# Four-layer macaron transformer with varied attention and feed-forward blocks, fp32

A Trainium2 kernel in Tile, and a series of changes to it. Each change is traced through the code, then its result is given.

The kernel runs feed-forward and attention blocks over four sequences of 512 rows, with `x`, its normalised copy `y` and the transposed `yT` kept in SBUF. In `l0_attn` one loop over `n` from -9 to `NT + 3` calls the functions of `stages` for sixteen tiles of 128 rows, each at its own lag, and those of `parts` once per sequence at a fixed step and place. `relative` writes products with `E` into the `qes` buffers, whose columns 32 to 63 hold `NEG`, and stores them to the DRAM tile `skews[b]`. `relative_by_key` loads them back with a row step of 1023, and `scores` adds them to the query-key products before the softmax. Recorded accesses to each tile order the engines, a tile's slot is freed after its last access, and work issued through `pin`, `mm_in_order` or `transpose_in_order` keeps its program order.

## The inputs

The reference program's inputs, by name, type and shape:

~~~text
L0_attn_x: float32 [4, 512, 128]
L0_attn_w_qkv: float32 [384, 128]
L0_attn_w_out: float32 [128, 128]
L0_attn_rel_emb: float32 [129, 8]
L0_ffn_input_patterns: float32 [1024, 128]
L0_ffn_process_input_weights: float32 [512, 1024]
L0_ffn_process_values: float32 [512, 64]
L0_ffn_output_input_weights: float32 [1024, 64]
L0_ffn_output_patterns: float32 [1024, 128]
L1_attn_Wq: float32 [128, 128]
L1_attn_Wk: float32 [128, 128]
L1_attn_Wv: float32 [128, 128]
L1_attn_Wo: float32 [128, 128]
L1_attn_Wb: float32 [128, 16]
L1_attn_bb: float32 [16]
L1_ffn_in_proj_w: float32 [384, 128]
L1_ffn_in_proj_b: float32 [384]
L1_ffn_out_proj_w: float32 [128, 128]
L1_ffn_out_proj_b: float32 [128]
L1_ffn_gate_w: float32 [8, 128]
L1_ffn_gate_b: float32 [8]
L1_ffn_expert_w: float32 [8, 128, 128]
L1_ffn_expert_b: float32 [8, 128]
L1_ffn_ln1_w: float32 [128]
L1_ffn_ln1_b: float32 [128]
L1_ffn_ln2_w: float32 [128]
L1_ffn_ln2_b: float32 [128]
L2_attn_Wqkv: float32 [384, 128]
L2_attn_Wout: float32 [128, 128]
L2_ffn_router_w: float32 [128, 8]
L2_ffn_router_b: float32 [8]
L2_ffn_w1: float32 [8, 128, 1024]
L2_ffn_b1: float32 [8, 1024]
L2_ffn_w2: float32 [8, 512, 128]
L2_ffn_b2: float32 [8, 128]
L3_attn_Wq: float32 [128, 128]
L3_attn_bq: float32 [128]
L3_attn_Wk: float32 [128, 128]
L3_attn_bk: float32 [128]
L3_attn_Wv: float32 [128, 128]
L3_attn_bv: float32 [128]
L3_attn_Wo: float32 [128, 128]
L3_attn_bo: float32 [128]
L3_ffn_wqkv: float32 [2, 128, 1536]
L3_ffn_q_scale: float32 [2, 64]
L3_ffn_k_scale: float32 [2, 64]
L3_ffn_wo: float32 [2, 512, 128]
L3_ffn_ln_g: float32 [2, 128]
L3_ffn_ln_b: float32 [2, 128]
L3_ffn_w1: float32 [2, 128, 682]
L3_ffn_b1: float32 [2, 682]
L3_ffn_w2: float32 [2, 341, 128]
L3_ffn_b2: float32 [2, 128]
~~~

## The kernel

This version passes the check below. Parts that the changes do not touch are left out, as marked.

~~~python
import math
from collections import deque
from contextlib import contextmanager
import numpy as np
import concourse.bass as bass
import concourse.tile as tile
from concourse import mybir
from concourse._compat import with_exitstack
from concourse.bass import ts
from concourse.masks import make_identity
F32, I32 = mybir.dt.float32, mybir.dt.int32
AF = mybir.ActivationFunctionType
ALU = mybir.AluOpType
AX = mybir.AxisListType
P = 128
B, S, D, H, HD = 4, 512, 128, 16, 8
NT = B * S // P
TB = S // P
NEG = -1.0e30
BIG = 3.0e38
GONE = -3.0e38
SC8 = 1.0 / math.sqrt(HD)
HID = int(D * 4 * 2 / 3)
HCH = [(0, 128), (128, 128), (256, HID - 256)]
KI, KP, KO = 128, 64, 128
SLOTS = NT + 7
# ... lines 27 to 32 left out
    def __call__(self, t, name):
        a, b = self.at[name]
        return t[:, a:b]
# ... lines 36 to 42 left out
CONST = Columns([
# ... lines 44 to 51 left out
WS = Columns([
# ... lines 53 to 71 left out
VEC = Columns([
# ... lines 73 to 76 left out
WA = max(W0.n, W3.n)
@with_exitstack
def tile_macaron(ctx, tc, x_in, const_in, vec_in, w0_in, ws_in, ws3_in, w2f_in, w3_in, out):
    nc = tc.nc
    pool = lambda name, **kw: tc.tile_pool(name=name, bufs=1, **kw)
# ... lines 82 to 84 left out
    @contextmanager
    def banks(name, **bufs):
        with pool(name, space=bass.MemoryType.PSUM) as p:
            psum["pool"], psum["bufs"] = p, bufs or {"s": 4, "t": 2, "m": 2}
            yield
    def bank(tag, name):
        n = 2 if tag in "kqd" else 1
        return psum["pool"].tile([P, n * 512], F32, tag=tag, name=name, bufs=psum["bufs"][tag])
    x = keep.tile([P, NT, D], F32, name="x")
    nc.sync.dma_start(x, x_in)
    cst = keep.tile([P, CONST.n], F32, name="cst")
    nc.scalar.dma_start(cst, const_in)
    w0 = keep.tile([P, WA], F32, tag="wa", name="w0")
    for a, b in ((W0.at["ip"][0], W0.at["ip"][1]), (W0.at["piw"][0], W0.at["op"][1]), (W0.at["wqkv"][0], W0.n)):
        nc.sync.dma_start(w0[:, a:b], w0_in[:, a:b])
    vec = keep.tile([P, VEC.n], F32, name="vec")
    nc.scalar.dma_start(vec, vec_in.partition_broadcast(P))
    ws3 = keep.tile([P, WS3.n], F32, name="ws3")
    nc.sync.dma_start(ws3, ws3_in)
    ident = keep.tile([P, P], F32, name="ident")
    make_identity(nc, ident)
    onesm = keep.tile([P, P], F32, name="onesm")
    nc.gpsimd.memset(onesm, 1.0 / D)
    ones = keep.tile([P, P], F32, name="ones")
    nc.gpsimd.memset(ones, 1.0)
    def const(name):
        return CONST(cst, name)
    CT, ST, causal, kmask, kmax = const("CT"), const("ST"), const("causal"), const("kmask"), const("kmax")
    y = keep.tile([P, NT, D], F32, name="y")
    yT = keep.tile([P, B, S], F32, name="yT")
# ... lines 115 to 122 left out
    def mm(dst, lhsT, rhs, start=True, stop=True):
        nc.tensor.matmul(dst, lhsT=lhsT, rhs=rhs, start=start, stop=stop)
    def transpose(dst, src):
        return nc.tensor.transpose(dst, src, ident[: src.shape[0], : src.shape[0]])
    def mm_in_order(dst, lhsT, rhs, start=True, stop=True):
        tc.keep_in_program_order(nc.tensor.matmul(dst, lhsT=lhsT, rhs=rhs, start=start, stop=stop))
    def transpose_in_order(dst, src):
        tc.keep_in_program_order(transpose(dst, src))
    def bcast(ap, n):
        return ap[:, :, None].to_broadcast([ap.shape[0], ap.shape[1], n])
    def rows(ap, n):
        return ap[:, None, :].to_broadcast([ap.shape[0], n, ap.shape[1]])
    def inverse_root(sb, dst, src, name, op, c, eng=None):
        n = src.shape[-1]
        v = sb.tile([P, 3, n], F32, tag=name, name=name, bufs=2)
# ... lines 138 to 151 left out
    def layernorm(sb, dst, src):
        st = sb.tile([P, NT, 6], F32, tag="ln_st", name="ln_st")
        mv = sb.tile([P, NT, 2], F32, tag="ln_mv", name="ln_mv")
# ... lines 155 to 157 left out
        r = sb.tile([P, NT], F32, tag="ln_r", name="ln_r")
# ... lines 159 to 171 left out
    def statistics(src, b, eng=None):
        st = keep.tile([P, TB, 6], F32, tag="ln_st", name="ln_st", bufs=2)
        mv = keep.tile([P, TB, 2], F32, tag="ln_mv", name="ln_mv", bufs=3)
        r = keep.tile([P, TB], F32, tag="ln_r", name="ln_r", bufs=3)
        for t in range(TB):
            nc.vector.bn_stats(st[:, t, :], src[:, b * TB + t, :])
            nc.vector.bn_aggr(mv[:, t, :], st[:, t, :])
        inverse_root(keep, r, mv[:, :, 1], "ir4", ALU.add, 1e-5, eng or nc.gpsimd)
        return mv, r
    def scaled(dst, src, b, stats):
        mv, r = stats
        for t in range(b * TB, b * TB + TB):
            i = t - b * TB
            nc.vector.tensor_scalar(dst[:, t, :], src[:, t, :], mv[:, i, 0:1], r[:, i : i + 1], ALU.subtract, ALU.mult)
    def normalize(dst, src, b, eng=None):
        scaled(dst, src, b, statistics(src, b, eng))
    def turn(b):
        pt = bank("m", "pt_y")
        for t in range(TB):
            transpose_in_order(pt[:, ts(t, P)], y[:, b * TB + t, :])
        nc.scalar.copy(yT[:, b, :], pt)
    clock, chains = [0], []
    def chain(b):
        parts = deque()
        chains.append([b, clock[0], parts])
        return lambda gap, f, products=True: parts.append((gap, f, products))
# ... lines 198 to 208 left out
    def leave_normed(b, spare, gap, eng=None):
        st = []
        spare(1, lambda: st.append(statistics(x, b, eng)), False)
        def scale():
            scaled(y, x, b, st[0])
            ready.add(b)
        spare(gap, scale, False)
        spare(gap, lambda: turn(b))
    ready = set()
    def finish_chains(b=None):
        for c in list(chains):
            while b in (None, c[0]) and c[2]:
                run(c)
    def take(b):
        finish_chains(b)
        if b in ready:
            ready.discard(b)
            return True
        return False
    def begin_sequence(b):
        if not take(b):
            normalize(y, x, b)
            turn(b)
# ... lines 232 to 239 left out
    def project_out(sb, o, rec, wo):
        ao = sb.tile([P, D], F32, tag="ao", name="ao", bufs=2)
# ... lines 242 to 249 left out
        aoT = sb.tile([P, P], F32, tag="aoT", name="aoT", bufs=2)
# ... lines 251 to 254 left out
    def softmax_heads(sb, s, n):
        m = s.shape[1]
        mx = sb.tile([P, m], F32, tag="sm_mx", name="sm_mx")
# ... lines 258 to 260 left out
        sm = sb.tile([P, m], F32, tag="sm_sm", name="sm_sm", bufs=2)
# ... lines 262 to 264 left out
    def softmax8(sb, lg):
        r = sb.tile([P, lg.shape[1]], F32, tag="s8", name="s8")
# ... lines 267 to 272 left out
    def first_max(sb, g, name):
        n = g.shape[1]
        m = sb.tile([P, n], F32, tag="fm", name="fm")
        oh = sb.tile([P, n, 8], F32, tag=name, name=name)
# ... lines 277 to 282 left out
    def l0_ffn(tag):
        with pool(tag) as sb:
            begin(sb)
            acc = sb.tile([P, 8, B], F32, name="acc")
            ip = W0(w0, "ip")
            for c in range(8):
                for b in range(B):
                    pa = bank("s", "pa")
                    mm(pa, ip[:, ts(c, P)], yT[:, b, :])
                    ga = sb.tile([P, S], F32, tag="ga", name="ga", bufs=2)
                    nc.scalar.activation(ga, pa, AF.Gelu, accum_out=acc[:, c, b : b + 1])
            def top(vals, n, k, name):
                w = sb.tile([B, n], F32, tag=f"w{n}", name=f"w_{name}")
                first = None
                for i in range(k // 8):
                    m8 = sb.tile([B, 8], F32, tag=f"m8{min(i, 1)}", name="m8", bufs=2)
                    nc.vector.max(m8, vals if i == 0 else w)
                    nc.vector.match_replace(w, m8, vals if i == 0 else w, GONE)
                    first = m8 if first is None else first
                return w, first
            def masked(w, vals, n, name, **kw):
                r = sb.tile([B, n], F32, tag=f"r{n}", name=name)
                nc.vector.scalar_tensor_tensor(r, w, GONE, vals, ALU.is_equal, ALU.mult, **kw)
                return r
            def columns(row, n, name):
# ... lines 308 to 310 left out
                r = sb.tile([P, n, B], F32, tag="cols", name=name, bufs=2)
                nc.vector.tensor_copy(r, pt[:, : n * B].rearrange("p (n b) -> p n b", b=B))
                return r
            ra = sb.tile([B, 1024], F32, tag="ra", name="ra")
# ... lines 315 to 325 left out
            pa = sb.tile([B, 512], F32, name="pact")
            nc.scalar.activation(pa, pp[:B, :], AF.Gelu)
            w, first = top(pa, 512, KP, "proc")
            nm = sb.tile([B, 1], F32, name="nm")
            nc.vector.tensor_scalar_mul(nm, first[:, 0:1], -1.0)
            ea = sb.tile([B, 512], F32, name="ea")
            nc.scalar.activation(ea, pa, AF.Exp, bias=nm)
            sm = sb.tile([B, 1], F32, name="sm")
# ... lines 334 to 336 left out
            pwT = columns(pw, 4, "pwT")
            pg = bank("m", "pg")
            pv = W0(w0, "pv").rearrange("p (c n) -> p c n", n=64)
            for c in range(4):
                mm(pg[:64, :B], pv[:, c, :], pwT[:, c, :], c == 0, c == 3)
            agg = sb.tile([64, B], F32, name="agg")
            nc.vector.tensor_copy(agg, pg[:64, :B])
            oa = sb.tile([B, 1024], F32, tag="ra", name="oa")
            oiw = W0(w0, "oiw")
# ... lines 346 to 355 left out
            o4 = sb.tile([B, D], F32, name="o4")
# ... lines 357 to 364 left out
    def l0_attn():
        pin = tc.keep_in_program_order
        with pool("l0a") as sb:
            wqkv, wo, E = W0(w0, "wqkv"), W0(w0, "wo"), W0(w0, "E")
            qes, v2s, kms = [], [], []
            for i in range(3):
                qes.append(sb.tile([P, H, 64], F32, name=f"qe{i}"))
                nc.gpsimd.memset(qes[i], NEG)
            for i in range(2):
                v2s.append(sb.tile([P, 16, 8, 2 * VW], F32, name=f"v2{i}"))
# ... lines 375 to 377 left out
                kms.append(sb.tile([P, 4, 32 + S], F32, name=f"km{i}"))
                nc.gpsimd.memset(kms[i][:, :, 0:32], 0.0)
            skews = []
            for b in range(B):
                skews.append(dram.tile([1, 32 + S * 1024], F32, tag=f"skew{b}", name=f"skew{b}"))
                nc.sync.dma_start(skews[b][:, 0:32], qes[0][0:1, 0, 32:64])
            stats, qT, steps, rel, ao, aoT = {}, {}, {}, {}, {}, {}
            def stat(b):
                stats[b] = None if take(b) else statistics(x, b, None if b else nc.vector)
            def scale(b):
                if stats[b]:
                    scaled(y, x, b, stats[b])
            def features(b):
                if stats[b]:
                    turn(b)
            def queries(b):
                pq = bank("m", "pq")
                mm_in_order(pq, wqkv[:, 0:128], yT[:, b, :])
                qT[b] = sb.tile([P, S], F32, tag="qT", name="qT", bufs=2)
                pin(nc.scalar.copy(qT[b], pq))
            def relative(n):
                b, t = n // TB, n % TB
                pe = bank("m", "pe")
                mm_in_order(pe, qT[b][:, ts(t, P)], E)
                qe, pe3 = qes[n % 3][:, :, 0:32], pe.rearrange("p (h o) -> p h o", o=32)
                if t == 0:
                    pin(nc.vector.tensor_add(qe, pe3, rows(const("m0o"), H)))
                else:
                    pin(nc.scalar.copy(qe, pe3))
                at = 32 + t * P * 1024
                nc.sync.dma_start(
                    skews[b][0, at : at + P * 1024].rearrange("(p n) -> p n", p=P), qes[n % 3].rearrange("p h o -> p (h o)")
                )
            def relative_by_key(n):
                b, t = n // TB, n % TB
                if n % 2 == 0:
                    rel[n // 2] = sb.tile([P, 2, 1024], F32, tag="rel", name="rel", bufs=3)
                flat = skews[b][0, 0:1]
                for c in range(4):
                    src = bass.AP(flat.tensor, flat.offset + 31 + (t * P + 32 * c) * 1024, [[1023, 32], [1, 1024]])
                    nc.sync.dma_start(rel[n // 2][32 * c : 32 * c + 32, n % 2, :], src)
            def keys(b):
                pk = bank("m", "pk")
                mm_in_order(pk, wqkv[:, 128:256], yT[:, b, :])
                for j in range(4):
                    to, mj = kms[b % 2][:, j, 32:], kmask[:, j : j + 1]
                    if j % 2:
                        pin(nc.scalar.activation(to, pk, AF.Copy, scale=mj))
                    else:
                        pin(nc.vector.tensor_scalar_mul(to, pk, mj))
            def values(b, n4):
                pv = bank("m", "pv")
                for i in range(4):
                    n = n4 * 4 + i
                    m = 64 if n else 32
                    for a in range(0, P, m):
                        k = max(32 * n - 32, 0)
                        mm_in_order(pv[a : a + m, ts(i, D)], yT[:, b, k : k + m], wqkv[:, 256:384])
                to = v2s[b % 2][:, ts(n4, 4), :, :].rearrange("p n g c -> p (n g) c")
                src = pv.rearrange("p (n g d) -> p n g d", g=2, d=HD)
                if n4 % 2:
                    for h in range(2):
                        pin(nc.scalar.copy(to[64 * h : 64 * h + 64, :, VW * h : VW * h + HD], src[64 * h : 64 * h + 64, :, h, :]))
                else:
                    a = const("pm2")
                    mask = bass.AP(a.tensor, a.offset, [list(a.ap[0]), [0, 32], [HD, 2], [1, HD]])
                    pin(nc.vector.tensor_mul(to.rearrange("p n (g c) -> p n g c", c=VW)[:, :, :, :HD], src, mask))
            def scores(n):
                if n % 2:
                    return
                b = n // TB
                pg = [bank("s", "pg0") for _ in range(4)]
                for t2 in range(2):
                    for c in range(4):
                        for g in range(4):
                            k = 32 * ((n % TB + t2) * 4 + c)
                            mm_in_order(
                                pg[g][32 * c : 32 * c + 32, ts(t2, 256)].rearrange("p (j k) -> p j k", k=64),
                                qT[b][32 * g : 32 * g + 32, k : k + 32], kms[b % 2][32 * g : 32 * g + 32, :, k : k + 64],
                            )
                s = sb.tile([P, 2, H, 64], F32, tag="s", name="s", bufs=3)
                for g in range(4):
                    pin(nc.vector.tensor_add(
                        s[:, :, ts(g, 4), :].rearrange("p t h k -> p t (h k)"),
                        pg[g].rearrange("p (t n) -> p t n", t=2), rel[n // 2][:, :, ts(g, 256)],
                    ))
                for i in range(2):
                    mx = sb.tile([P, H], F32, tag="mx", name="mx", bufs=3)
                    si = s[:, i, :, :]
                    pin(nc.vector.tensor_reduce(mx, si, AX.X, ALU.max))
                    nc.gpsimd.tensor_sub(si, si, bcast(mx, 64))
                    steps[n + i] = si
            def exponentials(n):
                pin(nc.scalar.activation(steps[n], steps[n], AF.Exp, scale=SC8))
            def turn_weights(n):
                s = steps[n].rearrange("p (a h) k -> p a (h k)", h=2)
                PT = sb.tile([P, 8, P], F32, tag="PT", name="PT", bufs=2)
                for half in range(2):
                    pt = bank("t", "pt0")
                    for i in range(4):
                        transpose_in_order(pt[:, ts(i, P)], s[:, 4 * half + i, :])
                    pin(nc.scalar.copy(PT[:, ts(half, 4), :].rearrange("p a b -> p (a b)"), pt))
                steps[n] = PT
            def with_values(n):
                b, t = n // TB, n % TB
                PT = steps.pop(n)
                po = bank("m", "po_l0")
                for hp in range(8):
                    for c in range(4):
                        mm_in_order(
                            po[32 * c : 32 * c + 32, ts(hp, 2 * VW)], PT[:, hp, ts(c, 32)], v2s[b % 2][:, t * 4 + c, hp, :]
                        )
                o = po[:, : H * VW].rearrange("p (h c) -> p h c", c=VW)
                rec = sb.tile([P, H], F32, tag="rec", name="rec", bufs=2)
                pin(nc.vector.reciprocal(rec, o[:, :, HD]))
                if t == 0:
                    ao[b] = sb.tile([P, TB, D], F32, tag="ao", name="ao", bufs=2)
                pin(nc.vector.tensor_mul(ao[b][:, t, :].rearrange("p (h d) -> p h d", d=HD), o[:, :, :HD], bcast(rec, HD)))
            def turn_sums(b):
                pt = bank("m", "pt_o")
                for t in range(TB):
                    transpose_in_order(pt[:, ts(t, P)], ao[b][:, t, :])
                aoT[b] = sb.tile([P, S], F32, tag="aoT", name="aoT", bufs=2)
                pin(nc.scalar.copy(aoT[b], pt))
            def output(b):
                po = bank("m", "po")
                for t in range(TB):
                    mm_in_order(po[:, ts(t, D)], aoT[b][:, ts(t, P)], wo)
                xb = x[:, ts(b, TB), :].rearrange("p t d -> p (t d)")
                pin(nc.vector.tensor_add(xb, po, xb))
                leave_normed(b, chain(b), 4)
            parts = [
                (stat, -9, 4), (scale, -8, 4), (features, -7, 4), (queries, -6, 4), (keys, -4, 4),
# ... lines 511 to 517 left out
            for n in range(-9, NT + 4):
                for place, (part, lag) in enumerate(stages):
                    if part and 0 <= n - lag < NT:
                        part(n - lag)
                    for f, at, when in parts:
                        b, rest = divmod(n - at, TB)
                        if place == when and not rest and 0 <= b < B:
                            f(b)
                    if n >= 0 or place == 0:
                        tick()
    def masked_keys(sb, src):
        km = sb.tile([P, 4, S], F32, tag="km", name="km", bufs=2)
        for j in range(4):
            mj = kmask[:, j : j + 1]
            if j % 2:
                nc.scalar.activation(km[:, j, :], src, AF.Identity, scale=mj)
            else:
                nc.vector.tensor_scalar_mul(km[:, j, :], src, mj)
        return km
    LEAD = 5
    VW = HD + 1
    MIX = dict(k=1, q=2, o=1, m=1)
    def marked_keys(sb, src, bias):
        km = sb.tile([P, 4, S], F32, tag="km", name="km", bufs=2)
        for j in range(4):
            mj, bj = kmask[:, j : j + 1], bias[:, j : j + 1]
            if j % 2:
                nc.scalar.activation(km[:, j, :], src, AF.Identity, scale=mj, bias=bj)
            else:
                nc.vector.tensor_scalar(km[:, j, :], src, mj, bj, ALU.mult, ALU.add)
        return km
    def attention_tiles(sb):
        vh, nm = [], []
        for i in range(2):
            v = sb.tile([P, TB, H * VW + 32 - VW], F32, tag=f"vh{i}", name=f"vh{i}")
            nc.gpsimd.memset(v, 1.0)
            vh.append(v)
            n = sb.tile([P, TB, P], F32, tag=f"nm{i}", name=f"nm{i}")
# ... lines 556 to 558 left out
    def values(vh, b, wv, bias):
        pv = bank("m", "pv")
        for t in range(TB):
            mm_in_order(pv[:, ts(t, D)], yT[:, b, ts(t, P)], wv)
        b3 = bass.AP(bias.tensor, bias.offset, [list(bias.ap[0]), [0, TB], [HD, H], [1, HD]])
        nc.vector.tensor_add(
            vh[:, :, : H * VW].rearrange("p t (h c) -> p t h c", c=VW)[:, :, :, :HD],
            pv.rearrange("p (t h d) -> p t h d", h=H, d=HD), b3,
        )
    def dense_attention(sb, prepare, finish, wo, masked):
        vhs, nms = attention_tiles(sb)
        seqs, units = {}, [(b, j) for b in range(B) for j in range(4)]
        n_steps = TB * len(units)
        qxs, PTs, pos, later = {}, {}, {}, {}
        order = [0, 3, 2, 1]
        def seq(b):
            if b not in seqs:
                seqs[b] = {"vh": vhs[b % 2], "ao": sb.tile([P, TB, D], F32, tag="ao", name="ao", bufs=2)}
            return seqs[b]
        def maxima(step, half):
            (b, j), qt = units[step // TB], order[step % TB]
            qT, km = seqs[b]["q"], seqs[b]["k"]
            nk = (qt + 1) * P if masked else S
            pq = bank("q", "pq_at")
# ... lines 583 to 594 left out
            for i in range(2):
                at = 64 * half + 32 * i + HD * (j ^ 1)
                s = sb.tile([P, S], F32, tag="s", name="s")
# ... lines 598 to 601 left out
        def queries(u):
            b, j = units[u]
            pm = bank("m", "pm_at")
            for qt in range(TB):
                transpose_in_order(pm[:, ts(qt, P)], nms[j % 2][:, qt, :])
            qx = sb.tile([P, S], F32, tag="qx", name="qx", bufs=2)
            nc.vector.tensor_add(qx, pm, seqs[b]["q"])
            qxs[u] = qx
        def scores(step, half):
            u, kt = step // TB, step % TB
            b, j = units[u]
            q0 = kt * P if masked else 0
            pk = bank("k", "pk_at").rearrange("p (i n) -> p i n", i=2)
            for i in range(2):
                g = half * 2 + i
                mm_in_order(
                    pk[:, i, q0:], seqs[b]["k"][32 * g : 32 * g + 32, j, ts(kt, P)], qxs[u][32 * g : 32 * g + 32, q0:]
                )
            return pk
        def weights(step, half, pk):
            q0 = step % TB * P if masked else 0
            PT = sb.tile([P, 2, S], F32, tag="PT", name="PT", bufs=4)
# ... lines 624 to 630 left out
        def with_values(step, half):
            u, kt = step // TB, step % TB
            b, j = units[u]
            q0 = kt * P if masked else 0
            if kt == 0 and half == 0:
                pos[u] = bank("o", "po_at")
            PT = PTs.pop((step, half))
            for i in range(2):
                g = half * 2 + i
                at = (4 * g + j) * VW
                mm_in_order(
                    pos[u][32 * g : 32 * g + 32, q0:], seqs[b]["vh"][:, kt, at : at + 32], PT[:, i, q0:],
                    kt == 0, kt == TB - 1,
                )
        def end(u):
# ... lines 646 to 651 left out
            rec = sb.tile([P, 16], F32, tag="rec", name="rec", bufs=2)
# ... lines 653 to 656 left out
        def output(b):
# ... lines 658 to 660 left out
            aoT = sb.tile([P, S], F32, tag="oT", name="aoT")
# ... lines 662 to 683 left out
        for n in range(-LEAD, n_steps + 5):
            for half in range(2):
# ... lines 686 to 690 left out
                if 1 <= n <= n_steps:
                    with_values(n - 1, half)
                    if half and n % TB == 0:
                        u = n // TB - 1
                        oTs[u] = sb.tile([P, S], F32, tag="oT", name="oT")
# ... lines 696 to 701 left out
    def l1_ffn(tag, xb):
        with pool(tag) as sb, banks(tag + "ps", **MIX):
            bq, bk = WS(ws, "1f_bq"), WS(ws, "1f_bk")
            bkm = sb.tile([P, 4], F32, name="bkm")
            nc.vector.scalar_tensor_tensor(bkm, kmask, bk, kmax, ALU.mult, ALU.add)
            def prepare(b, vh, seq):
                def norm():
                    seq["ready"] = take(b)
                    if not seq["ready"]:
                        seq["stats"] = statistics(x, b, nc.gpsimd if b else nc.vector)
                def scale():
                    if not seq["ready"]:
                        scaled(y, x, b, seq.pop("stats"))
                def features():
                    if not seq["ready"]:
                        turn(b)
                def rotate():
                    pw = bank("m", "pw")
                    mm_in_order(pw, const("perm"), yT[:, b, :])
                    seq["in"] = sb.tile([P, S], F32, tag="qin", name="qin")
                    t2 = sb.tile([P, S], F32, tag="s", name="t2")
# ... lines 723 to 725 left out
                def queries():
                    pq = bank("m", "pq1")
                    mm_in_order(pq, WS(ws, "1f_wq"), seq["in"])
                    seq["q"] = sb.tile([P, S], F32, tag="qT", name="qT", bufs=2)
                    nc.scalar.activation(seq["q"], pq, AF.Identity, bias=bq)
                def keys():
                    pk = bank("m", "pk1")
                    mm_in_order(pk, WS(ws, "1f_wk"), seq["in"])
                    kT = sb.tile([P, S], F32, tag="kT", name="kT")
                    nc.scalar.copy(kT, pk)
                    seq["k"] = marked_keys(sb, kT, bkm)
# ... lines 737 to 746 left out
    def l1_experts(sb, b):
# ... lines 748 to 751 left out
        def statistics_of_y():
            st["y"] = statistics(y, b, eng)
        def affine(n):
            scaled(y, y, b, st["y"])
            eng.tensor_mul(yb, yb, rows(VEC(vec, f"ln{n}w"), TB))
            eng.tensor_add(yb, yb, rows(VEC(vec, f"ln{n}b"), TB))
        def gates():
# ... lines 759 to 761 left out
            g = st["g"] = sb.tile([P, TB, 8], F32, tag="g", name="g", bufs=2)
            r = st["r"] = sb.tile([P, TB], F32, tag="s8", name="s8", bufs=2)
# ... lines 764 to 767 left out
        def choice():
# ... lines 769 to 773 left out
            g2 = sb.tile([P, TB, 8], F32, tag="g2", name="g2")
# ... lines 775 to 778 left out
        def turn_gates():
# ... lines 780 to 782 left out
            st["gT"] = sb.tile([8, S], F32, tag="gT", name="gT")
# ... lines 784 to 796 left out
        def residual():
            nc.vector.scalar_tensor_tensor(xb, yb, 0.5, xb, ALU.mult, ALU.add)
# ... lines 799 to 812 left out
    def l1_attn():
        with pool("l1a") as sb, banks("l1aps", d=2, m=3, o=1):
            w, wo = WS(ws, "1a_w"), WS(ws, "1a_wo")
            vms = []
            for i in range(2):
                vms.append(sb.tile([P, TB, 4, D], F32, name=f"vm{i}"))
                nc.gpsimd.memset(vms[i], 0.0)
            seqs, steps = {}, {}
            def project(n):
                b, t = n // TB, n % TB
                if t == 0:
                    begin_sequence(b)
                    seqs[b] = {
                        "qkv": sb.tile([P, TB, 400], F32, tag="qkv", name="qkv", bufs=2),
                        "sq": sb.tile([P, TB, 256], F32, tag="sq", name="sq"),
# ... lines 828 to 835 left out
            def scale(b):
                qkv, vm = seqs[b]["qkv"], vms[b % 2]
                rn = sb.tile([P, TB * 32], F32, tag="rn", name="rn")
                nc.vector.tensor_reduce(rn, seqs[b].pop("sq").rearrange("p t (h d) -> p (t h) d", d=HD), AX.X, ALU.add)
                inverse_root(sb, rn, rn, "ir128", ALU.max, 1e-24)
                beta = sb.tile([P, TB, H], F32, tag="beta", name="beta")
                nc.vector.tensor_add(beta, qkv[:, :, 384:400], rows(VEC(vec, "1a_bb"), TB))
                nc.scalar.activation(beta, beta, AF.Sigmoid)
                qk = qkv[:, :, 0:256].rearrange("p t (h d) -> p t h d", d=HD)
                r4 = rn.rearrange("p (t h) -> p t h", t=TB)[:, :, :, None].to_broadcast([P, TB, 32, HD])
                nc.vector.tensor_mul(qk, qk, r4)
                for t in range(TB):
                    a = vm[:, t, 0, 0:1]
                    to = bass.AP(a.tensor, a.offset, [list(a.ap[0]), [32, 4], [D + HD, 4], [1, HD]])
                    nc.vector.tensor_mul(
                        to, qkv[:, t, 256:384].rearrange("p (g j d) -> p g j d", g=4, j=4),
                        beta[:, t, :].rearrange("p (g j) -> p g j", g=4)[:, :, :, None].to_broadcast([P, 4, 4, HD]),
                    )
            def to_features(n):
# ... lines 855 to 859 left out
                qkT = sb.tile([P, 2, P], F32, tag="qkT", name="qkT", bufs=3)
                nc.scalar.copy(qkT.rearrange("p a b -> p (a b)"), pt[:, 0:256])
                qm = sb.tile([P, 4, P], F32, tag="qm", name="qm", bufs=2)
                nc.vector.tensor_tensor(qm, rows(qkT[:, 0, :], 4), bcast(kmask, P), ALU.mult)
                steps[n] = {"qkT": qkT, "qm": qm}
            def scores(n):
                qkT, qm = steps[n]["qkT"], steps[n].pop("qm")
                PT = sb.tile([P, H, P], F32, tag="PT", name="PT", bufs=2)
                for half in range(2):
                    pss = bank("d", "ps_1a")
                    for i in range(2):
                        g = 2 * half + i
                        mm_in_order(
                            pss[:, ts(i, 512)], qkT[32 * g : 32 * g + 32, 1, :],
                            qm[32 * g : 32 * g + 32].rearrange("p j l -> p (j l)"),
                        )
                    to = PT[:, ts(half, 8), :]
                    if half:
                        nc.scalar.copy(to.rearrange("p h l -> p (h l)"), pss)
                        nc.gpsimd.affine_select(
                            to, to, pattern=[[0, 8], [1, P]], base=0, channel_multiplier=-1, compare_op=ALU.is_ge, fill=0.0
                        )
                    else:
                        nc.vector.tensor_mul(to, pss.rearrange("p (h l) -> p h l", l=P), rows(const("m1"), 8))
                steps[n]["PT"] = PT
            def with_values(n):
                b, t = n // TB, n % TB
                vm, st = vms[b % 2], steps[n]
                po = bank("m", "po_1a")
                if t:
                    mm_in_order(po[:, :P], seqs[b]["state"], st["qkT"][:, 0, :], True, False)
                for j in range(4):
                    for g in range(4):
                        mm_in_order(
                            po[32 * g : 32 * g + 32, :P], vm[:, t, j, 32 * g : 32 * g + 32], st["PT"][:, 4 * g + j, :],
                            t == 0 and j == 0, j == 3,
                        )
                if t < TB - 1:
                    pst = bank("o", "pst")
                    a = vm[:, t, 0, 0:1]
                    v = bass.AP(a.tensor, a.offset, [list(a.ap[0]), [32, 4], [D + HD, 4], [1, HD]])
                    mm_in_order(pst[:, :D], seqs[b]["qkv"][:, t, 128:256], v)
                    new = sb.tile([P, P], F32, tag="state", name="state", bufs=2)
                    nc.vector.tensor_mul(new, pst[:, :D], const("bd8"))
                    if t:
                        nc.gpsimd.tensor_add(new, new, seqs[b]["state"])
                    seqs[b]["state"] = new
                oT = sb.tile([P, P], F32, tag="oT", name="oT", bufs=2)
                nc.scalar.copy(oT, po[:, :P])
                steps[n] = {"oT": oT}
# ... lines 910 to 924 left out
    def l2_ffn(tag):
        with pool(tag) as sb, banks(tag + "ps", d=2, t=2, m=2):
            begin(sb)
            yd = dram.tile([P * NT, D], F32, tag="yd", name="yd")
            od = dram.tile([P * NT + P, D], F32, tag="od", name="od")
            nc.sync.dma_start(yd.rearrange("(p t) d -> p t d", t=NT), y)
            g = sb.tile([P, NT, 8], F32, name="g")
# ... lines 932 to 937 left out
            cum = [sb.tile([P, NT, 8], F32, name=f"cum{i}") for i in range(2)]
# ... lines 939 to 944 left out
            before = sb.tile([P, NT, 8], F32, name="before")
# ... lines 946 to 951 left out
            ni = sb.tile([P, 8], I32, name="ni")
            nf, base, end = (sb.tile([P, 8], F32, name=n) for n in ("nf", "base", "end"))
# ... lines 954 to 956 left out
            tri = sb.tile([P, 8, 8], F32, name="tri")
# ... lines 958 to 960 left out
            past = sb.tile([P, SLOTS, 8], F32, name="past")
            nc.vector.tensor_tensor(past, bcast(const("iota")[:, :SLOTS], 8), rows(end, SLOTS), ALU.is_ge)
            es = sb.tile([P, SLOTS], F32, name="es")
            nc.vector.tensor_reduce(es, past, AX.X, ALU.add)
            ei = sb.tile([P, SLOTS], I32, name="ei")
            nc.vector.tensor_scalar_min(ei, es, 7.0)
            to = sb.tile([P, NT, 8], F32, name="to")
            nc.vector.scalar_tensor_tensor(to, rows(base, NT), float(P), pos[:, 0:128].rearrange("p (t e) -> p t e", e=8), ALU.mult, ALU.add)
            nc.vector.tensor_mul(to, to, oh)
            di, qi = sb.tile([P, NT], I32, name="di"), sb.tile([P, NT], I32, name="qi")
            df, slot, place = (sb.tile([P, NT], F32, name=n) for n in ("df", "slot", "place"))
# ... lines 972 to 977 left out
            in_place = sb.tile([P, NT, P], F32, name="in_place")
            in_slot = sb.tile([P, NT, SLOTS], F32, name="in_slot")
# ... lines 980 to 985 left out
            come, go = sb.tile([P, SLOTS], I32, name="come"), sb.tile([P, SLOTS], I32, name="go")
            none = sb.tile([P, SLOTS], F32, name="none")
# ... lines 988 to 991 left out
            def load(s):
                e = nc.values_load(ei[0:1, s : s + 1], engines=[mybir.EngineType.SP], min_val=0, max_val=7)
                w[s] = sb.tile([P, W2F.n], F32, tag="w", name="w", bufs=5)
                nc.sync.dma_start(w[s], w2f_in[bass.ds(e, 1), :, :].rearrange("e p n -> (e p) n"))
            def fetch(s):
                xg = sb.tile([P, D], F32, tag="xg", name="xg", bufs=4)
                nc.gpsimd.indirect_dma_start(xg, None, yd[:, :], bass.IndirectOffsetOnAxis(ap=come[:, s : s + 1], axis=0))
                xT[s] = xg
            def to_features(s):
                pt = bank("t", "pt_x")
                transpose_in_order(pt[:, :P], xT[s])
                xT[s] = sb.tile([P, P], F32, tag="xT", name="xT", bufs=3)
                nc.scalar.copy(xT[s], pt[:, :P])
            def hidden(s):
# ... lines 1006 to 1009 left out
                hT[s] = sb.tile([P, 4, P], F32, tag="hT", name="hT", bufs=3)
                for c in range(4):
                    sg = sb.tile([P, P], F32, tag="sg", name="sg", bufs=4)
# ... lines 1013 to 1015 left out
            def result(s):
# ... lines 1017 to 1020 left out
                o = sb.tile([P, D], F32, tag="o", name="o", bufs=4)
# ... lines 1022 to 1024 left out
            def send(s):
                nc.gpsimd.indirect_dma_start(od[:, :], bass.IndirectOffsetOnAxis(ap=go[:, s : s + 1], axis=0), out_rows.pop(s), None)
# ... lines 1027 to 1030 left out
            oall = sb.tile([P, NT, D], F32, name="oall")
            nc.sync.dma_start(oall, od[: P * NT, :].rearrange("(p t) d -> p t d", t=NT))
            nc.vector.scalar_tensor_tensor(x, oall, 0.5, x, ALU.mult, ALU.add)
    def l2_attn():
        with pool("l2a") as sb:
            begin(sb)
            for b in range(B):
                qk = []
                for n in "qk":
# ... lines 1040 to 1042 left out
                    t1 = sb.tile([P, S], F32, tag=f"t{n}", name="t1", bufs=2)
                    t2 = sb.tile([P, S], F32, tag="t2", name="t2")
# ... lines 1045 to 1050 left out
                v4 = sb.tile([P, 16, D], F32, tag="v4", name="v4")
# ... lines 1052 to 1060 left out
                s = sb.tile([P, TB, 512], F32, tag="s", name="s")
# ... lines 1062 to 1078 left out
                for t in range(TB):
# ... lines 1080 to 1082 left out
                    PT = sb.tile([P, 4, P], F32, tag="PT", name="PT", bufs=2)
# ... lines 1084 to 1091 left out
    def l3_attn():
        with pool("l3a") as sb:
            with banks("l3apa", **MIX):
                def prepare(b, vh, seq):
                    def first(n):
                        p1 = bank("m", "p1")
                        mm_in_order(p1, WS3(ws3, f"3a_{n}"), yT[:, b, :])
                        seq[n] = sb.tile([P, S], F32, tag=f"t{n}", name="t1", bufs=2)
                        nc.vector.scalar_tensor_tensor(seq[n], p1, WS3(ws3, f"3a_b{n}"), CT, ALU.add, ALU.mult)
                    def second(n):
                        p2 = bank("m", "p2")
                        mm_in_order(p2, WS3(ws3, f"3a_{n}s"), yT[:, b, :])
                        t2 = sb.tile([P, S], F32, tag="t2", name="t2", bufs=2)
# ... lines 1105 to 1119 left out
    def l3_ffn(w3, tag, first):
        with pool(tag) as sb, banks(tag + "ps", d=3, m=2):
# ... lines 1122 to 1125 left out
            def W(l, name):
                return W3(w3, f"{name}{l}")
            def tmp(name):
                return sb.tile([P, S], F32, tag="tmp", name=name, bufs=4)
            def act(*args, **kw):
                tc.keep_in_program_order(nc.scalar.activation(*args, **kw))
            def act_copy(dst, src):
                tc.keep_in_program_order(nc.scalar.copy(dst, src))
            def pair(name):
                return bank("d", name)
# ... lines 1136 to 1144 left out
            def open_unit(u):
# ... lines 1146 to 1148 left out
                hT = sb.tile([P, S], F32, tag="hT", name="hT", bufs=2)
                shift(hT, yT[:, b, :])
                kT = sb.tile([P, 4, 64 + S], F32, tag="kT", name="kT", bufs=2)
                nc.gpsimd.memset(kT[:, :, 0:64], 0.0)
                u_state[u] |= {"hT": hT, "kT": kT}
            def project(step):
# ... lines 1155 to 1162 left out
                sq = sb.tile([P, 16, 64], F32, tag="sq", name="sq")
                act(sq.rearrange("p h d -> p (h d)"), p, AF.Square)
                tab = W(l, "tab").rearrange("p (t f i d) -> p t f i d", t=TB, f=2, i=2)[:, t]
                t1 = sb.tile([P, 16, 64], F32, tag="t1", name="t1", bufs=3)
                t2 = sb.tile([P, 16, 64], F32, tag="t2", name="t2")
# ... lines 1168 to 1174 left out
                rn = sb.tile([P, 16], F32, tag="rn", name="rn", bufs=4)
# ... lines 1176 to 1179 left out
                v = sb.tile([P, S], F32, tag="v", name="v", bufs=7)
                act_copy(v, pv)
                vb = sb.tile([P, S], F32, tag="vb", name="vb", bufs=7)
# ... lines 1183 to 1188 left out
            def to_features(step):
# ... lines 1190 to 1197 left out
                qT = sb.tile([P, 4, P], F32, tag="qT", name="qT", bufs=3)
# ... lines 1199 to 1204 left out
            def weights(step):
# ... lines 1206 to 1217 left out
                s = sb.tile([P, 8, P], F32, tag="s", name="s", bufs=3)
                mask = const("m3") if t else const("m3f")
                nc.vector.tensor_tensor(s, ps.rearrange("p (h k) -> p h k", k=P), rows(mask, 8), ALU.add)
                nm = sb.tile([P, 8], F32, tag="nm", name="nm", bufs=3)
                nc.vector.tensor_reduce(nm, s, AX.X, ALU.max, negate=True)
                s_state[step] |= {"s": s, "nm": nm}
            def exponentials(step):
                s, nm = s_state[step]["s"], s_state[step].pop("nm")
                sm = sb.tile([P, 8], F32, tag="sm", name="sm", bufs=2)
                for i in range(8):
                    si = s[:, i, :]
                    act(si, si, AF.Exp, bias=nm[:, i : i + 1], accum_out=sm[:, i : i + 1])
                nc.vector.reciprocal(sm, sm)
                nc.gpsimd.tensor_mul(s, s, bcast(sm, P))
            def turn_weights(step):
                s = s_state[step].pop("s")
                pt = pair("pt3")
                for i in range(8):
                    transpose_in_order(pt[:, ts(i, P)], s[:, i, :])
                PT = sb.tile([P, 8, P], F32, tag="PT", name="PT", bufs=2)
                act_copy(PT.rearrange("p h n -> p (h n)"), pt)
                s_state[step]["PT"] = PT
            def with_values(step):
                u, t = step // TB, step % TB
                st = s_state[step]
                PT = st["PT"]
                po = bank("m", "po3")
                for fc in range(4):
                    for w, v in enumerate((st["vb"], st["v"])):
                        for r in range(2):
                            h = 2 * fc + r
                            mm_in_order(
                                po[64 * r : 64 * r + 64, fc * P + w * 64 : fc * P + w * 64 + 64],
                                v[:, ts(h, 64)], PT[:, r * 4 + fc, ts(w, 64)],
                            )
                if t == 0:
                    u_state[u]["oT"] = sb.tile([P, 4, S], F32, tag="oT", name="oT")
                nc.vector.tensor_copy(u_state[u]["oT"][:, :, ts(t, P)], po.rearrange("p (c n) -> p c n", n=P))
                s_state.pop(step - 1, None)
            def attended(u):
# ... lines 1258 to 1264 left out
                h2 = sb.tile([P, S], F32, tag="h2", name="h2", bufs=2)
# ... lines 1266 to 1275 left out
            def variance(u):
# ... lines 1277 to 1280 left out
                rs = sb.tile([P, TB], F32, tag="rs", name="rs", bufs=2)
# ... lines 1282 to 1284 left out
                nc.vector.scalar_tensor_tensor(
                    dg.rearrange("p (t n) -> p t n", n=P), rows(ident, TB), float(D), bcast(rs, P), ALU.mult, ALU.mult
                )
                u_state[u]["dg"] = dg
            def normed(u):
                l, b = units[u]
                h2 = u_state[u]["h2"]
                pb = bank("m", "pb3")
                mm_in_order(pb, onesm, u_state[u].pop("dg"))
                nc.vector.tensor_mul(h2, h2, pb)
                nc.vector.tensor_scalar(h2, h2, W(l, "lg"), W(l, "lb"), ALU.mult, ALU.add)
            def hidden(u, c):
                l, b = units[u]
                at, n = HCH[c]
                h2, w1 = u_state[u]["h2"], W(l, "w1")
                if c == 0:
                    u_state[u]["hh"] = sb.tile([P, 3, S], F32, tag="hh", name="hh")
                p = pair("pag")
                mm_in_order(p[:n, 0:512], w1[:, HID + at : HID + at + n], h2)
                mm_in_order(p[:n, 512:1024], w1[:, at : at + n], h2)
                ge = tmp("ge")
                act(ge[:n, :], p[:n, 0:512], AF.Gelu, bias=W(l, "b1g")[:n, c : c + 1])
# ... lines 1307 to 1309 left out
            def close_unit(u):
                l, b = units[u]
                hh = u_state[u]["hh"]
                w2 = W(l, "w2").rearrange("p (c n) -> p c n", n=D)
                z = yT[:, b, :]
                pz = bank("m", "pz2")
                for c, (_, n) in enumerate(HCH):
# ... lines 1317 to 1319 left out
            def leave(b):
                pt = bank("m", "pt_z")
                for t in range(TB):
                    transpose_in_order(pt[:, ts(t, P)], yT[:, b, ts(t, P)])
                xb = x[:, ts(b, TB), :].rearrange("p t d -> p (t d)")
                nc.vector.scalar_tensor_tensor(xb, pt, 0.5, xb, ALU.mult, ALU.add)
                if first:
                    leave_normed(b, chain(b), 4)
                else:
                    nc.sync.dma_start(out[:, ts(b, TB), :], x[:, ts(b, TB), :])
            if first:
                for l in range(2):
# ... lines 1332 to 1338 left out
            later = {}
            for u in range(len(units)):
                for f, after, place in parts:
                    later.setdefault((u * TB + after, place), []).append((f, u))
                later.setdefault((u * TB - 2, 0), []).append((norm_unit, u))
                later.setdefault((u * TB - 1, 0), []).append((open_unit, u))
            for n in range(-2, n_steps + 14):
                for place, (part, lag) in enumerate((
                    (project, 0), (exponentials, 4), (to_features, 2), (weights, 3), (turn_weights, 5), (with_values, 6)
                )):
                    for f, u in later.pop((n, place), ()):
                        f(u)
                    if 0 <= n - lag < n_steps:
# ... lines 1352 to 1354 left out
    with pool("ws") as wp:
        ws = wp.tile([P, WS.n], F32, name="ws")
        nc.sync.dma_start(ws, ws_in)
        with banks("ps0"):
            l0_ffn("l0f")
            l0_attn()
            l0_ffn("l0g")
        w3 = keep.tile([P, WA], F32, tag="wa", name="w3")
        nc.sync.dma_start(w3[:, : W3.n], w3_in)
        with pool("l1x") as xb:
            l1_ffn("l1f", xb)
            l1_attn()
            l1_ffn("l1g", xb)
            l2_ffn("l2f")
        with banks("ps2"):
            l2_attn()
        l2_ffn("l2g")
# ... lines 1372 to 1407 left out
def _rotary_tables():
# ... lines 1409 to 1415 left out
    power = (t - S // 2).astype(np.float64) / 32.0
    scale = base[None, :] ** power[:, None]
    scale = np.concatenate([scale, scale], -1)
    sign = np.where(np.arange(64) < 32, -1.0, 1.0)[None, :]
    c, s = np.cos(freqs), np.sin(freqs) * sign
    tabs = np.stack([8 * c * scale, c / scale, 8 * s * scale, s / scale], 1).astype(f)
    return tabs.reshape(TB, P, 256).transpose(1, 0, 2).reshape(P, TB * 256)
def _chunks(a):
    return a.reshape(-1, P, a.shape[1]).transpose(1, 0, 2)
def _layouts(d):
# ... lines 1426 to 1428 left out
    E = np.zeros((H, HD, H, 32), np.float32)
    for h in range(H):
        E[h, :, h, :] = d["L0_attn_rel_emb"][33:65].T
    w0 = W0.pack({
        "ip": d["L0_ffn_input_patterns"].T, "piw": _chunks(d["L0_ffn_process_input_weights"].T),
        "pv": _chunks(d["L0_ffn_process_values"]), "oiw": d["L0_ffn_output_input_weights"].T,
        "op": _chunks(d["L0_ffn_output_patterns"]), "wqkv": qkv0.T, "wo": d["L0_attn_w_out"].T,
        "E": E.reshape(D, H * 32),
    })
# ... lines 1438 to 1489 left out
def kernel(**inputs):
# ... lines 1491 to 1494 left out
    args = [
        nc.dram_tensor(n, a.shape, mybir.dt.from_np(a.dtype), kind="ExternalInput").ap() for n, a in arrays.items()
    ]
    args.append(nc.dram_tensor("out_0_dram", (P, NT, D), F32, kind="ExternalOutput").ap())
# ... lines 1499 to 1504 left out
~~~

## The check

Each version is built for the chip and then run in the instruction-level simulator with its race detector on. The run must end, and the outputs must be finite and agree with the reference within bounds. A version can fail by a data race (a PSUM bank conflict among them), a semaphore race, a deadlock, NaN or inf, wrong values, a read of memory that it has not written, or a refusal by the build. The simulator fills memory that was never written with NaN and refuses most reads of bytes that still belong to an earlier tile. Tile gives a tile its slot at its first write; tiles of one tag take their slots in the order in which the code first writes them, while other ready work may be reordered; a deadlock over slots is found when the kernel is built.

## Change 1, to the kernel above

~~~diff
--- before.py
+++ after.py
@@ -367,7 +367,7 @@
         with pool("l0a") as sb:
             wqkv, wo, E = W0(w0, "wqkv"), W0(w0, "wo"), W0(w0, "E")
             qes, v2s, kms = [], [], []
-            for i in range(3):
+            for i in range(2):
                 qes.append(sb.tile([P, H, 64], F32, name=f"qe{i}"))
                 nc.gpsimd.memset(qes[i], NEG)
             for i in range(2):
@@ -381,7 +381,7 @@
             for b in range(B):
                 skews.append(dram.tile([1, 32 + S * 1024], F32, tag=f"skew{b}", name=f"skew{b}"))
                 nc.sync.dma_start(skews[b][:, 0:32], qes[0][0:1, 0, 32:64])
-            stats, qT, steps, rel, ao, aoT = {}, {}, {}, {}, {}, {}
+            stats, twice, qT, steps, rel, ao, aoT = {}, {}, {}, {}, {}, {}, {}
             def stat(b):
                 stats[b] = None if take(b) else statistics(x, b, None if b else nc.vector)
             def scale(b):
@@ -390,6 +390,16 @@
             def features(b):
                 if stats[b]:
                     turn(b)
+            def repeated(b):
+                twice[b] = sb.tile([P, 16, P], F32, tag="twice", name="twice")
+                a = yT[:, b, 0:1]
+                for n, to in (([[0, 4], [1, 32]], twice[b][:, 0, :]), ([[32, 15], [0, 2], [1, 64]], twice[b][:, 1:, :])):
+                    src = bass.AP(a.tensor, a.offset, [list(a.ap[0])] + n)
+                    if len(n) == 2:
+                        to = to.rearrange("p (r k) -> p r k", k=32)
+                    else:
+                        to = to.rearrange("p n (r k) -> p n r k", k=64)
+                    pin(nc.scalar.copy(to, src))
             def queries(b):
                 pq = bank("m", "pq")
                 mm_in_order(pq, wqkv[:, 0:128], yT[:, b, :])
@@ -399,19 +409,19 @@
                 b, t = n // TB, n % TB
                 pe = bank("m", "pe")
                 mm_in_order(pe, qT[b][:, ts(t, P)], E)
-                qe, pe3 = qes[n % 3][:, :, 0:32], pe.rearrange("p (h o) -> p h o", o=32)
+                qe, pe3 = qes[n % 2][:, :, 0:32], pe.rearrange("p (h o) -> p h o", o=32)
                 if t == 0:
                     pin(nc.vector.tensor_add(qe, pe3, rows(const("m0o"), H)))
                 else:
                     pin(nc.scalar.copy(qe, pe3))
                 at = 32 + t * P * 1024
                 nc.sync.dma_start(
-                    skews[b][0, at : at + P * 1024].rearrange("(p n) -> p n", p=P), qes[n % 3].rearrange("p h o -> p (h o)")
+                    skews[b][0, at : at + P * 1024].rearrange("(p n) -> p n", p=P), qes[n % 2].rearrange("p h o -> p (h o)")
                 )
             def relative_by_key(n):
                 b, t = n // TB, n % TB
                 if n % 2 == 0:
-                    rel[n // 2] = sb.tile([P, 2, 1024], F32, tag="rel", name="rel", bufs=3)
+                    rel[n // 2] = sb.tile([P, 2, 1024], F32, tag="rel", name="rel", bufs=2)
                 flat = skews[b][0, 0:1]
                 for c in range(4):
                     src = bass.AP(flat.tensor, flat.offset + 31 + (t * P + 32 * c) * 1024, [[1023, 32], [1, 1024]])
@@ -428,11 +438,7 @@
             def values(b, n4):
                 pv = bank("m", "pv")
                 for i in range(4):
-                    n = n4 * 4 + i
-                    m = 64 if n else 32
-                    for a in range(0, P, m):
-                        k = max(32 * n - 32, 0)
-                        mm_in_order(pv[a : a + m, ts(i, D)], yT[:, b, k : k + m], wqkv[:, 256:384])
+                    mm_in_order(pv[:, ts(i, D)], twice[b][:, n4 * 4 + i, :], wqkv[:, 256:384])
                 to = v2s[b % 2][:, ts(n4, 4), :, :].rearrange("p n g c -> p (n g) c")
                 src = pv.rearrange("p (n g d) -> p n g d", g=2, d=HD)
                 if n4 % 2:
@@ -507,7 +513,7 @@
                 pin(nc.vector.tensor_add(xb, po, xb))
                 leave_normed(b, chain(b), 4)
             parts = [
-                (stat, -9, 4), (scale, -8, 4), (features, -7, 4), (queries, -6, 4), (keys, -4, 4),
+                (stat, -9, 4), (scale, -8, 4), (features, -7, 4), (queries, -6, 4), (repeated, -5, 4), (keys, -4, 4),
                 (lambda b: values(b, 0), -3, 4), (lambda b: values(b, 1), -2, 4), (lambda b: values(b, 2), -1, 4),
                 (lambda b: values(b, 3), 0, 4), (turn_sums, 7, 4), (output, 7, 6),
             ]
~~~

Each sequence's rows of `yT` are copied into a new tile `twice` that `values` multiplies in one matmul per block, `qes` drops to two buffers, and `rel` to two slots. Two things are to be checked: whether the single slot of `twice` is free of `values(b - 1, 3)` when `repeated(b)` first writes it, and whether two `rel` slots cover the pairs live between `relative_by_key` and `scores`.

`twice` has no `bufs=` and its pool is opened with `bufs=1`, so it has one slot. `(repeated, -5, 4)` calls `repeated(b)` at `n = 4b - 5`; `values(b - 1, 3)`, the last reader of `twice[b - 1]`, comes at `n = 4b - 4`. The pinned ScalarE copy therefore waits for matmuls written one step later. For b = 1 and 2, at `n = -1` and 3, neither `turn_sums` nor `output` is called.

At `n = 7`, place 4, `repeated(3)` precedes `turn_sums(0)`, whose pinned copy into `aoT[0]` follows on ScalarE. At place 6 `output(0)` issues `mm_in_order` matmuls reading `aoT[0]`. `values(2, 3)` comes at `n = 8`, behind them on TensorE. The copy into `twice[3]` waits for the slot of `twice[2]`, that slot for `values(2, 3)`, this for `output(0)`, `output(0)` for `aoT[0]`, and `aoT[0]` for the copy into `twice[3]`.

The `rel` loads are unpinned and only `scores` reads them, in pair order, so two slots close no circle. The build stops on the slot of `twice`, and `w0` never leaves tag `wa` for `w3`.

Verdict: it deadlocks.

Result: the version deadlocked.

~~~text
DeadlockException: Deadlock detected!
Tile w3_2719 (needed by I-2720, InstDMACopy from kernel.py::1369) is waiting for a slot of tag 'wa' of pool 'keep' (bufs=1); all of that tag's slots are held by w0_64.
Tile twice_1312 (needed by I-1313, InstTensorCopy from kernel.py::402) is waiting for a slot of tag 'twice' (without tag= or offset=, a tile's tag is its name) of pool 'l0a' (bufs=1); all of that tag's slots are held by twice_934.
If the tiles on a line above must be live at the same time, raise bufs= for their tag or give some of them another tag.
  line 1505, in kernel: with tile.TileContext(nc) as tc:
~~~

## Change 2, to the kernel above

~~~diff
--- before.py
+++ after.py
@@ -364,7 +364,7 @@
                 nc.vector.scalar_tensor_tensor(xb, rows(pb[:, ts(b, D)], TB), 0.5, xb, ALU.mult, ALU.add)
     def l0_attn():
         pin = tc.keep_in_program_order
-        with pool("l0a") as sb:
+        with pool("l0a") as sb, banks("l0aps", d=2, m=3, o=1):
             wqkv, wo, E = W0(w0, "wqkv"), W0(w0, "wo"), W0(w0, "E")
             qes, v2s, kms = [], [], []
             for i in range(3):
@@ -393,7 +393,7 @@
             def queries(b):
                 pq = bank("m", "pq")
                 mm_in_order(pq, wqkv[:, 0:128], yT[:, b, :])
-                qT[b] = sb.tile([P, S], F32, tag="qT", name="qT", bufs=2)
+                qT[b] = sb.tile([P, S], F32, tag="qT", name="qT", bufs=3)
                 pin(nc.scalar.copy(qT[b], pq))
             def relative(n):
                 b, t = n // TB, n % TB
@@ -410,12 +410,11 @@
                 )
             def relative_by_key(n):
                 b, t = n // TB, n % TB
-                if n % 2 == 0:
-                    rel[n // 2] = sb.tile([P, 2, 1024], F32, tag="rel", name="rel", bufs=3)
+                rel[n] = sb.tile([P, 1024], F32, tag="rel", name="rel", bufs=5)
                 flat = skews[b][0, 0:1]
                 for c in range(4):
                     src = bass.AP(flat.tensor, flat.offset + 31 + (t * P + 32 * c) * 1024, [[1023, 32], [1, 1024]])
-                    nc.sync.dma_start(rel[n // 2][32 * c : 32 * c + 32, n % 2, :], src)
+                    nc.sync.dma_start(rel[n][32 * c : 32 * c + 32, :], src)
             def keys(b):
                 pk = bank("m", "pk")
                 mm_in_order(pk, wqkv[:, 128:256], yT[:, b, :])
@@ -443,45 +442,35 @@
                     mask = bass.AP(a.tensor, a.offset, [list(a.ap[0]), [0, 32], [HD, 2], [1, HD]])
                     pin(nc.vector.tensor_mul(to.rearrange("p n (g c) -> p n g c", c=VW)[:, :, :, :HD], src, mask))
             def scores(n):
-                if n % 2:
-                    return
-                b = n // TB
-                pg = [bank("s", "pg0") for _ in range(4)]
-                for t2 in range(2):
-                    for c in range(4):
-                        for g in range(4):
-                            k = 32 * ((n % TB + t2) * 4 + c)
-                            mm_in_order(
-                                pg[g][32 * c : 32 * c + 32, ts(t2, 256)].rearrange("p (j k) -> p j k", k=64),
-                                qT[b][32 * g : 32 * g + 32, k : k + 32], kms[b % 2][32 * g : 32 * g + 32, :, k : k + 64],
-                            )
-                s = sb.tile([P, 2, H, 64], F32, tag="s", name="s", bufs=3)
-                for g in range(4):
-                    pin(nc.vector.tensor_add(
-                        s[:, :, ts(g, 4), :].rearrange("p t h k -> p t (h k)"),
-                        pg[g].rearrange("p (t n) -> p t n", t=2), rel[n // 2][:, :, ts(g, 256)],
-                    ))
-                for i in range(2):
-                    mx = sb.tile([P, H], F32, tag="mx", name="mx", bufs=3)
-                    si = s[:, i, :, :]
-                    pin(nc.vector.tensor_reduce(mx, si, AX.X, ALU.max))
-                    nc.gpsimd.tensor_sub(si, si, bcast(mx, 64))
-                    steps[n + i] = si
+                b, t = n // TB, n % TB
+                pg = bank("d", "pg0")
+                for c in range(4):
+                    for g in range(4):
+                        k = 32 * (t * 4 + c)
+                        mm_in_order(
+                            pg[32 * c : 32 * c + 32, ts(g, 256)].rearrange("p (j k) -> p j k", k=64),
+                            qT[b][32 * g : 32 * g + 32, k : k + 32], kms[b % 2][32 * g : 32 * g + 32, :, k : k + 64],
+                        )
+                s = sb.tile([P, H, 64], F32, tag="s", name="s", bufs=4)
+                mx = sb.tile([P, H], F32, tag="mx", name="mx", bufs=3)
+                pin(nc.vector.tensor_add(s.rearrange("p h k -> p (h k)"), pg, rel.pop(n)))
+                pin(nc.vector.tensor_reduce(mx, s, AX.X, ALU.max))
+                nc.gpsimd.tensor_sub(s, s, bcast(mx, 64))
+                steps[n] = s
             def exponentials(n):
                 pin(nc.scalar.activation(steps[n], steps[n], AF.Exp, scale=SC8))
             def turn_weights(n):
                 s = steps[n].rearrange("p (a h) k -> p a (h k)", h=2)
+                pt = bank("d", "pt0")
+                for i in range(8):
+                    transpose_in_order(pt[:, ts(i, P)], s[:, i, :])
                 PT = sb.tile([P, 8, P], F32, tag="PT", name="PT", bufs=2)
-                for half in range(2):
-                    pt = bank("t", "pt0")
-                    for i in range(4):
-                        transpose_in_order(pt[:, ts(i, P)], s[:, 4 * half + i, :])
-                    pin(nc.scalar.copy(PT[:, ts(half, 4), :].rearrange("p a b -> p (a b)"), pt))
+                pin(nc.scalar.copy(PT.rearrange("p a b -> p (a b)"), pt))
                 steps[n] = PT
             def with_values(n):
                 b, t = n // TB, n % TB
                 PT = steps.pop(n)
-                po = bank("m", "po_l0")
+                po = bank("o", "po_l0")
                 for hp in range(8):
                     for c in range(4):
                         mm_in_order(
@@ -1357,7 +1346,8 @@
         nc.sync.dma_start(ws, ws_in)
         with banks("ps0"):
             l0_ffn("l0f")
-            l0_attn()
+        l0_attn()
+        with banks("ps1"):
             l0_ffn("l0g")
         w3 = keep.tile([P, WA], F32, tag="wa", name="w3")
         nc.sync.dma_start(w3[:, : W3.n], w3_in)
~~~

`l0_attn` gets its own PSUM pool, and `scores` handles one tile per step, with `rel` held per tile and `qT` in three slots. Two things are to be checked: whether every bank requested while `l0aps` is open has a tag that pool provides within eight banks, and whether `qT[b]`, `kms[b % 2]` and `rel[n]` still hold their own data when `scores` reads them at odd `n`.

`bank` gives two banks to a tag in `"kqd"`, so `d=2, m=3, o=1` takes 4 + 3 + 1 = 8. `pg0` and `pt0` use `d`, `po_l0` uses `o`, the rest `m`, and `ps0` is closed. This place holds.

`rel[n]` is one tile per step, taken by `rel.pop(n)`, and `qT[b]` keeps its slot until its last reader. `kms[b % 2]` is next written by `keys(b + 2)` at step `4b + 4`, behind the recorded reads traced before it. The fault is in the first call, `scores(0)`.

There each `g` takes 256 fp32 columns of `pg`, so `g` = 0 and 1 share one 2 KiB bank, and at `c` = 0 both write partitions 0 to 31. Their operands start at partitions 0 and 32, two row tiles. `mm_in_order` fixes only their order. The Trainium skill ("TensorE: Matmul & The Clock Gate") starts such matmuls about 4 ns apart, while 256 columns take over 100 ns. Its page "PSUM — Partial Sum Buffer" makes this a collision, error 1004 from four columns, so a chip is harmed too.

Verdict: it fails with a data race.

Result: the version failed with a data race.

~~~text
PsumBankConflict: PSUM bank conflict (core 0): PE WRITE(pg0_731) and the earlier PE WRITE(pg0_731) both use PSUM bank 3, partitions 0-31, and nothing orders them: the earlier instruction is PE instruction #144 and engine PE is only synchronized with PE instructions through #126. PSUM collision: two Tensor Engine matmuls from different row tiles (stationary operands at SBUF partitions 0 and 32, tiling mode 32x32) write the same PSUM bank quadrant (partitions 0-31 and 0-31) without ordering. The PE array runs different row tiles of one tiling mode concurrently; on trn2 this is NRT error 1004 (PSUM_COLLISION) at 4 or more fp32 columns per matmul and silently wrong sums at 1-2 columns. Order the two with a semaphore wait, or put them on different banks. (neuron-cc's scheduler fences such pairs, in a pass concourse does not run; Tile serializes the accesses to each PSUM bank.)
[cut]
~~~

## Change 3, to the kernel above

This one passes the check and is taken as given; a later change starts from it.

~~~diff
--- before.py
+++ after.py
@@ -381,7 +381,7 @@
             for b in range(B):
                 skews.append(dram.tile([1, 32 + S * 1024], F32, tag=f"skew{b}", name=f"skew{b}"))
                 nc.sync.dma_start(skews[b][:, 0:32], qes[0][0:1, 0, 32:64])
-            stats, qT, steps, rel, ao, aoT = {}, {}, {}, {}, {}, {}
+            stats, twice, qT, steps, rel, ao, aoT = {}, {}, {}, {}, {}, {}, {}
             def stat(b):
                 stats[b] = None if take(b) else statistics(x, b, None if b else nc.vector)
             def scale(b):
~~~

## Change 4, to the kernel above

~~~diff
--- before.py
+++ after.py
@@ -411,7 +411,7 @@
             def relative_by_key(n):
                 b, t = n // TB, n % TB
                 if n % 2 == 0:
-                    rel[n // 2] = sb.tile([P, 2, 1024], F32, tag="rel", name="rel", bufs=3)
+                    rel[n // 2] = sb.tile([P, 2, 1024], F32, tag="rel", name="rel", bufs=2)
                 flat = skews[b][0, 0:1]
                 for c in range(4):
                     src = bass.AP(flat.tensor, flat.offset + 31 + (t * P + 32 * c) * 1024, [[1023, 32], [1, 1024]])
~~~

The `rel` tag goes from three slots to two, each holding a pair of tiles. Two things are to be checked: whether the `scores` call that last reads a pair comes early enough to free its slot for the `relative_by_key` call two pairs on, and whether both halves of `rel[n // 2]` are loaded before `scores` adds them.

A pair's tile is written by eight `nc.sync.dma_start` loads, four from each of two `relative_by_key` calls. Its only readers are the four `nc.vector.tensor_add` of the even `scores` call, since the odd call returns at `if n % 2:`. With two slots, pair k + 2 takes its slot after the adds of `scores(2k)`. The adds are pinned; the loads are not, so a load without a slot is merely not ready, and other ready work such as the stores to `skews[b]` passes it. The first thing that needs pair k + 2 is `scores(2k + 4)`, written after `scores(2k)`. The load writes only that pair, and no later store touches the part of `skews[b]` that it reads, so nothing that `scores(2k)` waits for depends on it; the slot is freed and no circle closes.

An even `n` creates `rel[n // 2]` and fills half 0; the odd `n` fills half 1, and the four values of `c` cover all 128 partitions. The adds read `rel[n // 2][:, :, ts(g, 256)]`, both halves. The diff touches only `bufs=`, so all eight loads are traced ahead of the adds in the kernel's own order, and the recorded accesses make the adds wait for them.

Verdict: it passes the check.

Result: the version passed the check.

## Change 5, on top of change 3

~~~diff
--- before.py
+++ after.py
@@ -367,7 +367,7 @@
         with pool("l0a") as sb:
             wqkv, wo, E = W0(w0, "wqkv"), W0(w0, "wo"), W0(w0, "E")
             qes, v2s, kms = [], [], []
-            for i in range(3):
+            for i in range(2):
                 qes.append(sb.tile([P, H, 64], F32, name=f"qe{i}"))
                 nc.gpsimd.memset(qes[i], NEG)
             for i in range(2):
@@ -390,6 +390,16 @@
             def features(b):
                 if stats[b]:
                     turn(b)
+            def repeated(b):
+                twice[b] = sb.tile([P, 16, P], F32, tag="twice", name="twice")
+                a = yT[:, b, 0:1]
+                for n, to in (([[0, 4], [1, 32]], twice[b][:, 0, :]), ([[32, 15], [0, 2], [1, 64]], twice[b][:, 1:, :])):
+                    src = bass.AP(a.tensor, a.offset, [list(a.ap[0])] + n)
+                    if len(n) == 2:
+                        to = to.rearrange("p (r k) -> p r k", k=32)
+                    else:
+                        to = to.rearrange("p n (r k) -> p n r k", k=64)
+                    pin(nc.scalar.copy(to, src))
             def queries(b):
                 pq = bank("m", "pq")
                 mm_in_order(pq, wqkv[:, 0:128], yT[:, b, :])
@@ -399,19 +409,19 @@
                 b, t = n // TB, n % TB
                 pe = bank("m", "pe")
                 mm_in_order(pe, qT[b][:, ts(t, P)], E)
-                qe, pe3 = qes[n % 3][:, :, 0:32], pe.rearrange("p (h o) -> p h o", o=32)
+                qe, pe3 = qes[n % 2][:, :, 0:32], pe.rearrange("p (h o) -> p h o", o=32)
                 if t == 0:
                     pin(nc.vector.tensor_add(qe, pe3, rows(const("m0o"), H)))
                 else:
                     pin(nc.scalar.copy(qe, pe3))
                 at = 32 + t * P * 1024
                 nc.sync.dma_start(
-                    skews[b][0, at : at + P * 1024].rearrange("(p n) -> p n", p=P), qes[n % 3].rearrange("p h o -> p (h o)")
+                    skews[b][0, at : at + P * 1024].rearrange("(p n) -> p n", p=P), qes[n % 2].rearrange("p h o -> p (h o)")
                 )
             def relative_by_key(n):
                 b, t = n // TB, n % TB
                 if n % 2 == 0:
-                    rel[n // 2] = sb.tile([P, 2, 1024], F32, tag="rel", name="rel", bufs=3)
+                    rel[n // 2] = sb.tile([P, 2, 1024], F32, tag="rel", name="rel", bufs=2)
                 flat = skews[b][0, 0:1]
                 for c in range(4):
                     src = bass.AP(flat.tensor, flat.offset + 31 + (t * P + 32 * c) * 1024, [[1023, 32], [1, 1024]])
@@ -428,11 +438,7 @@
             def values(b, n4):
                 pv = bank("m", "pv")
                 for i in range(4):
-                    n = n4 * 4 + i
-                    m = 64 if n else 32
-                    for a in range(0, P, m):
-                        k = max(32 * n - 32, 0)
-                        mm_in_order(pv[a : a + m, ts(i, D)], yT[:, b, k : k + m], wqkv[:, 256:384])
+                    mm_in_order(pv[:, ts(i, D)], twice[b][:, n4 * 4 + i, :], wqkv[:, 256:384])
                 to = v2s[b % 2][:, ts(n4, 4), :, :].rearrange("p n g c -> p (n g) c")
                 src = pv.rearrange("p (n g d) -> p n g d", g=2, d=HD)
                 if n4 % 2:
@@ -507,7 +513,7 @@
                 pin(nc.vector.tensor_add(xb, po, xb))
                 leave_normed(b, chain(b), 4)
             parts = [
-                (stat, -9, 4), (scale, -8, 4), (features, -7, 4), (queries, -6, 4), (keys, -4, 4),
+                (stat, -9, 4), (scale, -8, 4), (features, -7, 4), (queries, -6, 4), (keys, -4, 4), (repeated, -4, 6),
                 (lambda b: values(b, 0), -3, 4), (lambda b: values(b, 1), -2, 4), (lambda b: values(b, 2), -1, 4),
                 (lambda b: values(b, 3), 0, 4), (turn_sums, 7, 4), (output, 7, 6),
             ]
~~~

A function `repeated` copies `yT` into `twice` right after `keys`, `values` multiplies from `twice` in whole-block matmuls, and `qes` and `rel` shrink to two. Two things are to be checked: whether `repeated(b)` is issued after the last read of `twice[b - 1]` and before the first of `twice[b]`, and whether two `rel` slots suffice for the lead of `relative_by_key` over `scores`.

`repeated` is entered at `(-4, 6)` and runs at `n = 4b - 4`, place 6. `values(b - 1, 3)` runs at that same `n`, place 4, and `values(b, 0)` at `4b - 3`. So every reader of `twice[b - 1]` is written before the copies into `twice[b]`, and every reader of `twice[b]` after them. The pinned ScalarE copies wait for the single slot only on earlier matmuls. Block 0 holds columns 0 to 31 four times; block i holds 64 columns from 32i - 32 twice, ending at 511. These are the rows that the split matmuls placed in `pv`.

A `rel` slot is freed by the adds of `scores(2k)`. The loads of pair k + 2 are unpinned and needed first by `scores(2k + 4)`, so a load without a slot holds nothing up and two slots suffice. `qes` uses `n % 2` for both write and store, and the recorded store of tile `n - 2` comes before the new write. `twice` adds 8 KiB per partition while `qes` and `rel` give back 4 + 8, so the pool shrinks.

Verdict: it passes the check.

Result: the version passed the check.
